# A change to a kernel

A Trainium2 kernel in raw Bass. Each change is traced through the code before it is run; then its result is given, and at the end why.

## The inputs

From the reference program:

~~~python
kernel_name = 'mk_decoder_preln_d4_seqx_r8_21dc7b'
~~~

The reference program's inputs, by name, type and shape:

~~~text
x: float32 [2, 512, 128]
ctx_768: float32 [2, 77, 96]
mask_BxS2_bf1: bool [2, 77]
mask_BxS2_bk0: bool [2, 77]
L0_attn_c_attn_kernel: float32 [384, 128]
L0_attn_c_attn_bias: float32 [384]
L0_attn_c_proj_kernel: float32 [128, 128]
L0_attn_c_proj_bias: float32 [128]
L0_xattn_g_norm: float32 [128]
L0_xattn_null_kv: float32 [2, 64]
L0_xattn_Wq: float32 [128, 1024]
L0_xattn_Wkv: float32 [96, 2048]
L0_xattn_Wout: float32 [1024, 128]
L0_xattn_g_out: float32 [128]
L0_ffn_Wr: float32 [128, 8]
L0_ffn_br: float32 [8]
L0_ffn_W1: float32 [8, 128, 512]
L0_ffn_b1: float32 [8, 512]
L0_ffn_W2: float32 [8, 512, 128]
L0_ffn_b2: float32 [8, 128]
L1_attn_Wq: float32 [128, 16, 64]
L1_attn_Wkv_down: float32 [128, 32]
L1_attn_Wk_up: float32 [32, 16, 64]
L1_attn_Wv_up: float32 [32, 16, 64]
L1_attn_Wout: float32 [16, 64, 128]
L1_xattn_ln_x_g: float32 [96]
L1_xattn_ln_x_b: float32 [96]
L1_xattn_ln_l_g: float32 [128]
L1_xattn_ln_l_b: float32 [128]
L1_xattn_qn_g: float32 [64]
L1_xattn_kn_g: float32 [64]
L1_xattn_Wq: float32 [128, 128]
L1_xattn_Wkv: float32 [256, 96]
L1_xattn_Wlkv: float32 [256, 128]
L1_xattn_Wo: float32 [128, 128]
L1_xattn_bo: float32 [128]
L1_ffn_w_gate: int32 [384, 128]
L1_ffn_w_up: int32 [384, 128]
L1_ffn_w_down: int32 [128, 384]
L2_attn_w_qkv: float32 [384, 128]
L2_attn_w_proj: float32 [128, 128]
L2_attn_b_proj: float32 [128]
L2_xattn_Wq: float32 [128, 128]
L2_xattn_bq: float32 [128]
L2_xattn_Wk: float32 [96, 128]
L2_xattn_bk: float32 [128]
L2_xattn_Wv: float32 [96, 128]
L2_xattn_bv: float32 [128]
L2_xattn_Wo: float32 [128, 128]
L2_xattn_bo: float32 [128]
L2_ffn_norm_weight: float32 [128]
L2_ffn_router_weight: float32 [16, 128]
L2_ffn_router_bias: float32 [16]
L2_ffn_fc1_weight: float32 [16, 512, 128]
L2_ffn_fc1_bias: float32 [16, 512]
L2_ffn_fc2_weight: float32 [16, 128, 512]
L2_ffn_fc2_bias: float32 [16, 128]
L3_attn_conv_w: float32 [128, 4]
L3_attn_Wq: float32 [128, 64]
L3_attn_Wkg: float32 [128, 64]
L3_attn_Wv: float32 [128, 128]
L3_attn_Wg: float32 [128, 128]
L3_attn_bg: float32 [128]
L3_attn_Wout: float32 [128, 128]
L3_attn_aug_balance: float32 [64]
L3_xattn_w_q: float32 [128, 128]
L3_xattn_b_q: float32 [128]
L3_xattn_w_k: float32 [96, 128]
L3_xattn_b_k: float32 [128]
L3_xattn_w_v: float32 [96, 128]
L3_xattn_b_v: float32 [128]
L3_xattn_w_o: float32 [128, 128]
L3_xattn_b_o: float32 [128]
L3_ffn_Wq: float32 [16, 128, 64]
L3_ffn_Wk: float32 [16, 128, 64]
L3_ffn_Wv: float32 [16, 8, 128, 64]
L3_ffn_Wo: float32 [16, 8, 64, 128]
L3_ffn_Wsel_v: float32 [16, 8, 128]
L3_ffn_Wsel_o: float32 [16, 8, 128]
L3_ffn_ln1_g: float32 [128]
L3_ffn_ln1_b: float32 [128]
L3_ffn_ln2_g: float32 [128]
L3_ffn_ln2_b: float32 [128]
L3_ffn_W1: float32 [128, 512]
L3_ffn_b1: float32 [512]
L3_ffn_W2: float32 [512, 128]
L3_ffn_b2: float32 [128]
~~~

## The kernel

This version passes the check below. Parts that the changes do not touch are left out, as marked.

~~~python
from contextlib import ExitStack
import numpy as np
import concourse.bass as bass
import concourse.mybir as mybir
from concourse.alu_op_type import AluOpType as ALU
ACT = mybir.ActivationFunctionType
AX = mybir.AxisListType
F32 = mybir.dt.float32
BF16 = mybir.dt.bfloat16
I32 = mybir.dt.int32
U8 = mybir.dt.uint8
U32 = mybir.dt.uint32
P = 128
B, S = 2, 512
T = B * S
NT = T // P
NQ = S // P
SC, DC = 77, 96
# ... lines 19 to 36 left out
        self.before_scores, self.after = before_scores or {}, after or {}
# ... lines 38 to 41 left out
def wait(eng, sem, value):
    if isinstance(value, int) and value <= 0:
        return
    eng.wait_ge(sem, value)
# ... lines 46 to 52 left out
def item(m, name, bank, times=1):
    m.items[name] = (bank, m.used[bank])
    m.used[bank] += times
def fill(m, pe, name, k=0):
    bank, base = m.items[name]
    wait(pe, m.emptied[bank], base + k)
# ... lines 59 to 62 left out
    bank, base = m.items[name]
# ... lines 64 to 68 left out
    bank, base = m.items[name]
# ... lines 70 to 93 left out
def turn_tensor(nc, pe, m, name):
    for j in range(2):
        m.turns_pe += 1
        pe.wait_ge(m.xn_ready, m.turns_pe)
        bank = fill(m, pe, f"{name}{j}")
        for t in range(4):
            last = nc.tensor.transpose(bank[:, t * P:(t + 1) * P], m.xn[:, 4 * j + t, :], m.ident[:, :])
# ... lines 101 to 103 left out
        bank = read(m, act, f"{name}{j}")
# ... lines 105 to 111 left out
def attend_tensor(nc, pe, m, a, before=None):
    for k in range(a.steps if a else LAG + NQ):
        if a:
# ... lines 115 to 117 left out
            wait(pe, m.exp_done, a.n0 + k - 3)
# ... lines 119 to 126 left out
        if c:
            u, qt = divmod(j, NQ)
            pe.wait_ge(m.probs_ready, c.n0 + j + 1)
            wait(pe, m.turned_taken[j % 2], c.half0 + j // 2)
            for kt in range(c.keys(qt) // P):
                last = nc.tensor.transpose(m.ps[4 + j % 2][:, kt * P:(kt + 1) * P],
                                           m.p[:, j % 4, kt * P:(kt + 1) * P], m.ident[:, :])
            last.then_inc(m.turned_ready, 1)
# ... lines 135 to 144 left out
def attend_vector(nc, dve, m, a, before=None):
# ... lines 146 to 162 left out
def attend_scalar(nc, act, m, a, before=None):
    def take(out, in_):
        return nc.scalar.activation(out, in_, ACT.Copy)
    for k in range(a.steps if a else SCALAR_TAKES):
        if a:
# ... lines 168 to 170 left out
            wait(act, m.turned_ready, a.n0 + k - 3)
            wait(act, m.rsum_ready, a.n0 + k - 3)
# ... lines 173 to 178 left out
def take_turned(copy, eng, m, a, j):
    u, qt = divmod(j, NQ)
    nb = a.keys(qt) // P
    eng.wait_ge(m.turned_ready, a.n0 + j + 1)
# ... lines 183 to 212 left out
        for bank in range(2):
# ... lines 214 to 218 left out
def turn_bank(pe, m, use):
    bank, uses, _ = use
    wait(pe, m.quad_taken[bank], uses)
    return m.ps[T_BANKS[bank]]
def turn_filled(eng, m, use):
    bank, _, count = use
    eng.wait_ge(m.quad_turned, count + 1)
    return m.ps[T_BANKS[bank]]
def quad_tensor(nc, pe, m, a, q, k, values, q_ready, v_ready, project):
    for i in range(SETS + 2):
        if i < SETS:
            b, j, qt = quad_set(i)
            q_ready(pe, b, j, qt)
            wait(pe, m.quad_exp, GROUP * (a.sets0 + i) + 3 - S_BANKS + 1 if i else GROUP * a.sets0)
# ... lines 233 to 240 left out
        if 0 <= n < SETS:
            for kt in range(n % NQ + 1):
                bank = turn_bank(pe, m, a.turn[n, kt])
                for g in range(GROUP):
                    if kt == 0:
                        pe.wait_ge(m.quad_exp, GROUP * (a.sets0 + n) + g + 1)
                    last = nc.tensor.transpose(bank[:, g * P:(g + 1) * P], m.quad_p[:, n % 2, g, kt * P:(kt + 1) * P],
                                               m.ident[:, :])
                last.then_inc(m.quad_turned, 1)
        n = i - 2
        if 0 <= n < SETS:
# ... lines 252 to 263 left out
            if a.ends_group(n):
                nc.tensor.matmul(m.ps[O_BANK][:, 0:P], m.zeros[:, :], m.ident[:, :], start=False, stop=True,
# ... lines 266 to 268 left out
                for t in range(NQ):
                    last = nc.tensor.matmul(bank[:, t * P:(t + 1) * P], m.quad_wide[:, group % 2, t, :], m.ident[:, :],
# ... lines 271 to 275 left out
def quad_take(copy, eng, m, a, n, kt):
    wait(eng, m.quad_values, a.sets0 + n - 1)
    bank = turn_filled(eng, m, a.turn[n, kt])
    copy(m.quad_pt[:, n % 2, kt, :], bank).then_inc(m.quad_taken[a.turn[n, kt][0]], 1)
def quad_scalar(nc, act, m, a, sum_column, take_output, take_ahead):
    def copy(out, in_):
        return nc.scalar.activation(out, in_, ACT.Copy)
# ... lines 283 to 315 left out
def quad_vector(nc, dve, m, a, invert, scale_output, before=None):
# ... lines 317 to 319 left out
        if before and i in before:
# ... lines 321 to 369 left out
def complete(nc, pe, m, name):
    for j in range(2):
        nc.tensor.matmul(m.ps[6 + j][:, 0:P], m.zeros[:, :], m.ident[:, :], start=False, stop=True,
# ... lines 373 to 375 left out
        bank = fill(m, pe, f"{name}{j}")
# ... lines 377 to 388 left out
        bank = read(m, dve, f"{name}{j}")
# ... lines 390 to 394 left out
def l0_attn_scalar(nc, act, m):
# ... lines 396 to 403 left out
    def take_output(b):
        bank = read(m, act, f"l0ao{b}")
        nc.scalar.activation(m.o_t[:, b * S:(b + 1) * S], bank[:, :], ACT.Copy).then_inc(emptied(m, f"l0ao{b}"), 1)
# ... lines 407 to 418 left out
        bank = read(m, dve, f"l0v{j}")
# ... lines 420 to 442 left out
def cross_tensor(nc, pe, m, a):
    nk, units = a.nk, cross_units()
    for k in range(XSTEPS + 6):
        if k < XSTEPS:
            b, half, qt = units[k]
            wait(pe, m.negmax_ready, a.s0 + k - 1)
# ... lines 449 to 452 left out
        if 0 <= j < XSTEPS:
            b, half, qt = units[j]
            pe.wait_ge(m.probs_ready, a.s0 + j + 1)
            wait(pe, m.cross_taken, a.x0 + j)
            for h in range(8):
                last = nc.tensor.transpose(m.ps[4 + h // 4][0:nk, (h % 4) * P:(h % 4 + 1) * P],
                                           m.xp[:, j % 3, h * nk:(h + 1) * nk], m.ident[:, :])
            last.then_inc(m.turned_ready, 1)
        j = k - 3 - (NQ - 1)
        if j >= 0:
            b, half, i = units[j]
            if i == 0:
                pe.wait_ge(m.cross_taken, a.x0 + j + NQ)
            a.values(pe, b, half, i)
def cross_vector(nc, dve, m, a):
# ... lines 468 to 470 left out
    for k in range(XSTEPS + 1):
        if k < XSTEPS:
            dve.wait_ge(m.scores_ready, a.s0 + k + 1)
            wait(dve, m.turned_ready, a.s0 + k - 2)
            scores = m.psum[:, 2 * (k % 2):2 * (k % 2) + 2, 0:4 * nk].rearrange("p g (h k) -> p g h k", k=nk)
            to = view(m.xp[:, k % 3, 0:8 * nk])
# ... lines 477 to 482 left out
        if j >= 0:
            dve.wait_ge(m.exp_done, a.s0 + j + 1)
            sums = m.xsum[:, 8 * j:8 * j + 8]
            m.dve.done(nc.vector.tensor_reduce(sums, m.xp[:, j % 3, 0:8 * nk].rearrange("p (h k) -> p h k", k=nk),
                                               AX.X, ALU.add))
            wait(dve, m.probs_ready, a.s0 + j - 1)
# ... lines 489 to 491 left out
def cross_scalar(nc, act, m, a):
    nk, units = a.nk, cross_units()
    for k in range(XSTEPS + 2):
        if k < XSTEPS:
            act.wait_ge(m.negmax_ready, a.s0 + k + 1)
            pr = m.xp[:, k % 3, 0:8 * nk]
            nc.scalar.activation(pr, pr, ACT.Exp).then_inc(m.exp_done, 1)
        j = k - 2
        if j >= 0:
            b, half, qt = units[j]
            act.wait_ge(m.turned_ready, a.s0 + j + 1)
            if b > 0 and qt == 0:
                a.unit_done(act, b - 1, half)
            nc.scalar.activation(m.xpt[0:nk, half, :, qt * P:(qt + 1) * P],
                                 m.psum[0:nk, 4:6, :].rearrange("p g (h q) -> p (g h) q", q=P),
                                 ACT.Copy).then_inc(m.cross_taken, 1)
def cross_gpsimd(nc, pool, m, a):
    nk = a.nk
    for k in range(XSTEPS):
        pool.wait_ge(m.rsum_ready, a.s0 + k + 1)
        pr = m.xp[:, k % 3, 0:8 * nk].rearrange("p (h k) -> p h k", k=nk)
# ... lines 513 to 516 left out
        bank = fill(m, pe, f"{name}{j}")
# ... lines 518 to 521 left out
def turn_back_tensor(nc, pe, m, name, turn):
    for j in range(2):
        copied(m, pe, f"{name}{j}")
        bank = fill(m, pe, f"{turn}{j}")
        for t in range(4):
            last = nc.tensor.transpose(bank[:, t * P:(t + 1) * P], m.y_t[:, (4 * j + t) * P:(4 * j + t + 1) * P],
                                       m.ident[:, :])
# ... lines 529 to 531 left out
        bank = read(m, act, f"{name}{j}")
# ... lines 533 to 536 left out
def l0_cross_tensor(nc, pe, m):
    w, a = m.w["l0x"], L0X
    nk = a.nk
    a.s0, a.x0 = m.steps0["l0x"], m.cross0["l0x"]
# ... lines 541 to 543 left out
        bank = fill(m, pe, f"l0xk{g}")
# ... lines 545 to 548 left out
        bank = fill(m, pe, f"l0xv{n}")
# ... lines 550 to 555 left out
        bank = fill(m, pe, f"l0xq{n}")
# ... lines 557 to 572 left out
        bank = fill(m, pe, name)
# ... lines 574 to 585 left out
def l0_cross_scalar(nc, act, m):
    w, a = m.w["l0x"], L0X
    a.s0, a.x0 = m.steps0["l0x"], m.cross0["l0x"]
    nk = a.nk
    act.wait_ge(m.keys_zero, 1)
    for g in range(NPAIR):
        bank = read(m, act, f"l0xk{g}")
        for e in range(2):
            at = (2 * g + e) * nk
            last = nc.scalar.activation(m.keys_own[64 * e:64 * e + 64, :, at:at + SC],
                                        bank[64 * e:64 * e + 64, 0:B * SC].rearrange("p (b k) -> p b k", k=SC), ACT.Copy)
        last.then_inc(emptied(m, f"l0xk{g}"), 1)
    turn_scalar(nc, act, m, "l0xn", scale=w["g_norm"])
    for g in range(NPAIR):
        bank = read(m, act, f"l0xq{2 * g}")
        nc.scalar.activation(m.wide[:, g, 0:S], bank[:, :], ACT.Copy,
# ... lines 602 to 605 left out
def l0_cross_vector(nc, dve, m):
    w, a = m.w["l0x"], L0X
    a.s0, a.x0 = m.steps0["l0x"], m.cross0["l0x"]
# ... lines 609 to 622 left out
        bank = read(m, dve, f"l0xv{n}")
# ... lines 624 to 628 left out
        bank = read(m, dve, f"l0xq{2 * g + 1}")
# ... lines 630 to 633 left out
        bank = read(m, dve, f"l0xo{n}")
# ... lines 635 to 641 left out
        bank = read(m, dve, f"l0xz{j}")
# ... lines 643 to 651 left out
def l0_cross_gpsimd(nc, pool, m):
    a = L0X
    a.s0 = m.steps0["l0x"]
# ... lines 655 to 684 left out
def l0_ffn_tensor(nc, pe, m):
# ... lines 686 to 689 left out
    bank = fill(m, pe, "l0fr")
# ... lines 691 to 694 left out
    for j in range(2):
        bank = fill(m, pe, f"l0fg{j}")
        for t in range(4):
            last = nc.tensor.transpose(bank[0:E0, t * P:(t + 1) * P], m.gates[:, 4 * j + t, :], m.ident[:, :])
# ... lines 699 to 702 left out
        bank = fill(m, pe, f"l0fy{j}")
# ... lines 704 to 728 left out
def l0_ffn_scalar(nc, act, m):
# ... lines 730 to 734 left out
    for j in range(2):
        bank = read(m, act, f"l0fg{j}")
        nc.scalar.activation(m.gate_t[0:E0, j * S:(j + 1) * S], bank[0:E0, :], ACT.Copy).then_inc(emptied(m, f"l0fg{j}"), 1)
    h0 = m.h0["l0f"]
    def one_pass(i):
        for k in range(16):
            s, fc = k // 8, k // 2 % 4
            act.wait_ge(m.hidden_ready, h0 + 16 * i + k + 1)
            wait(act, m.hidden_used, h0 + 16 * i + k - 3)
# ... lines 744 to 755 left out
    bank = read(m, dve, "l0fr")
# ... lines 757 to 824 left out
        bank = fill(m, pe, f"{name}{j}", USES[name].projection(2 * r + s) + what)
# ... lines 826 to 834 left out
def pair_project_scalar(nc, act, m, name, r, s, what, scale):
    for j in range(2):
        bank = read(m, act, f"{name}{j}", USES[name].projection(2 * r + s) + what)
        if what == 0:
            last = nc.scalar.activation(m.pair_q[s][:, j * S:(j + 1) * S], bank[:, :], ACT.Copy, scale=scale)
        elif what == 1:
            for e in range(2):
                last = nc.scalar.activation(m.pair_k[64 * e:64 * e + 64, s, e, j * S:(j + 1) * S],
                                            bank[64 * e:64 * e + 64, :], ACT.Copy)
        else:
            last = nc.scalar.activation(m.pair_v[s][:, 4 * j:4 * j + 4, :],
                                        bank[:, :].rearrange("p (t d) -> p t d", d=P), ACT.Copy)
# ... lines 847 to 851 left out
    after = next_pair(r, s)
# ... lines 853 to 893 left out
        bank = read(m, dve, f"{name}{b}", USES[name].output(2 * r + s))
        to = m.wide[:, bass.ds(2 * r + s, 1), b * S:(b + 1) * S].rearrange("p o n -> p (o n)")
        nc.vector.tensor_scalar(to, bank[:, :], 1.0, None, ALU.mult).then_inc(emptied(m, f"{name}{b}"), 1)
    def make(r, s, before=None):
# ... lines 898 to 912 left out
    bank = fill(m, pe, "l1aa0")
# ... lines 914 to 917 left out
    bank = fill(m, pe, "l1aw0")
# ... lines 919 to 926 left out
        bank = fill(m, pe, f"l1al{j}")
        nc.tensor.matmul(bank[:, :], w["down"], m.xn_t[:, j * S:(j + 1) * S], start=True,
                         stop=True).then_inc(filled(m, f"l1al{j}"), 1)
    bank = fill(m, pe, "l1at0")
# ... lines 931 to 953 left out
        bank, uses, _ = a.share[group]
# ... lines 955 to 958 left out
def l1_attn_scalar(nc, act, m):
    a = m.quad["l1a"]
    bank = read(m, act, "l1aa0")
    nc.scalar.activation(m.lat_q, bank, ACT.Copy, scale=64 ** -0.5).then_inc(emptied(m, "l1aa0"), 1)
    bank = read(m, act, "l1aw0")
    nc.scalar.activation(m.lat_out, bank, ACT.Copy).then_inc(emptied(m, "l1aw0"), 1)
    turn_scalar(nc, act, m, "l1an")
    for j in range(2):
        bank = read(m, act, f"l1al{j}")
        nc.scalar.activation(m.latent_t[:, j * S:(j + 1) * S], bank, ACT.Copy).then_inc(emptied(m, f"l1al{j}"), 1)
    bank = read(m, act, "l1aq0")
    nc.scalar.activation(m.latent_q[:, 0, 0:S], bank, ACT.Copy).then_inc(emptied(m, "l1aq0"), 1)
    def take_output(group):
        b, r = divmod(group, GROUP)
        bank = read(m, act, f"l1ao{group}")
        nc.scalar.activation(m.wide[:, r, b * S:(b + 1) * S], bank, ACT.Copy).then_inc(emptied(m, f"l1ao{group}"), 1)
    def take_ahead(group):
        b, r = divmod(group, GROUP)
        bank = turn_filled(act, m, a.ahead[group])
        nc.scalar.activation(m.latent_q[:, r, b * S:(b + 1) * S], bank, ACT.Copy).then_inc(
            m.quad_taken[a.ahead[group][0]], 1)
    quad_scalar(nc, act, m, a, lambda g, b, j, qt: m.quad_sum[:, b, qt, 4 * j + g:4 * j + g + 1], take_output, take_ahead)
    copy_out_scalar(nc, act, m, "l1ay", m.y_t)
def l1_attn_vector(nc, dve, m):
    a = m.quad["l1a"]
    norm_to_turn(nc, dve, m, m.x)
    bank = read(m, dve, "l1at0")
    nc.vector.tensor_copy(m.v[:, :, 0:LATENT], bank[:, 0:NT * LATENT].rearrange("p (t c) -> p t c", c=LATENT)).then_inc(
        emptied(m, "l1at0"), 1)
    def invert(group):
        b, r = divmod(group, GROUP)
        return nc.vector.reciprocal(m.quad_share[:, b, :, 4 * r:4 * r + 4], m.quad_sum[:, b, :, 4 * r:4 * r + 4])
    def scale_output(group, bank):
        b, r = divmod(group, GROUP)
        to = m.wide[:, r, b * S:(b + 1) * S]
        return nc.vector.tensor_tensor(to, to, bank, ALU.mult)
    quad_vector(nc, dve, m, a, invert, scale_output)
    add_to_x(nc, dve, m, "l1az")
def l1_attn_gpsimd(nc, pool, m):
    norm_gpsimd(nc, pool, m)
    nc.gpsimd.memset(m.pair_k[:, :, :, :], 0.0).then_inc(m.pair_zero, 1)
    def shares(group):
        b, r = divmod(group, GROUP)
        return m.quad_share[:, b, :, 4 * r:4 * r + 4]
    quad_gpsimd(nc, pool, m, m.quad["l1a"], 2 * GROUP, shares)
RMS_EPS = 1e-8
ALLK = S + SC
def l1_cross_units():
    return [(b, h, qt) for b in range(B) for h in range(2) for qt in range(NQ)]
def l1_cross_tensor(nc, pe, m):
    w = m.w["l1x"]
    pe.wait_ge(m.loaded["l1x"], 16)
    turn_tensor(nc, pe, m, "l1xn")
    turned(m, pe, "l1xn")
    tokens_tensor(nc, pe, m, "l1xq", m.xn_t, w["wq"])
    tokens_tensor(nc, pe, m, "l1xk", m.xn_t, w["wlk"])
    tokens_tensor(nc, pe, m, "l1xv", m.xn_t, w["wlv"])
    pe.wait_ge(m.context_normed, 1)
    bank = fill(m, pe, "l1xc0")
    for b in range(B):
        last = nc.tensor.transpose(bank[0:DC, b * SC:(b + 1) * SC], m.context[:, b, :], m.ident[0:SC, 0:SC])
    last.then_inc(filled(m, "l1xc0"), 1)
    copied(m, pe, "l1xc0")
    for b in range(B):
        bank = fill(m, pe, f"l1xd{b}")
        nc.tensor.matmul(bank[0:SC, 0:2 * P], m.context_norm_t[0:DC, b * SC:(b + 1) * SC], w["wkv"][0:DC, :], start=True,
                         stop=True).then_inc(filled(m, f"l1xd{b}"), 1)
    pe.wait_ge(m.rms_done, 1)
    for name, src in (("l1xqt", m.q_tok), ("l1xkt", m.k_tok)):
        for j in range(2):
            bank = fill(m, pe, f"{name}{j}")
            for t in range(4):
                last = nc.tensor.transpose(bank[:, t * P:(t + 1) * P], src[:, 4 * j + t, :], m.ident[:, :])
            last.then_inc(filled(m, f"{name}{j}"), 1)
    bank = fill(m, pe, "l1xct0")
    for b in range(B):
        last = nc.tensor.transpose(bank[:, b * SC:(b + 1) * SC], m.context_kv[0:SC, b, 0:P], m.ident[0:SC, 0:SC])
    last.then_inc(filled(m, "l1xct0"), 1)
    for name in ("l1xqt0", "l1xqt1", "l1xkt0", "l1xkt1", "l1xct0"):
        copied(m, pe, name)
    pe.wait_ge(m.low_row_ready, 1)
    s0, x0, units = m.steps0["l1x"], m.cross0["l1x"], l1_cross_units()
    for k in range(XSTEPS + 3):
        if k < XSTEPS:
            b, h, qt = units[k]
            pe.wait_ge(m.exp_done, s0 + k - 1)
            q = m.q_t[:, b * S + qt * P:b * S + (qt + 1) * P]
            nc.tensor.matmul(m.ps[2 * (k % 2)], q, m.pair_k[:, 0, h, b * S:(b + 1) * S], start=True, stop=True)
            bank = m.ps[2 * (k % 2) + 1]
            nc.tensor.matmul(bank[:, 0:SC], q, m.pair_k[:, 1, h, b * SC:(b + 1) * SC], start=True, stop=False)
            nc.tensor.matmul(bank[:, 0:SC], m.ones_bf[0:1, :], m.low_row[0:1, b * SC:(b + 1) * SC], start=False,
                             stop=True).then_inc(m.scores_ready, 1)
# ... lines 1051 to 1061 stand in the diff
            pe.wait_ge(m.cross_taken, x0 + j + 1)
            pe.wait_ge(m.tail_taken, j + 1)
            bank = fill(m, pe, f"l1xo{b}")
            for n in range(NQ + 1):
                for h in range(2):
                    hd = slice(64 * h, 64 * h + 64)
                    if n < NQ:
                        nc.tensor.matmul(bank[hd, :], m.v[:, b * NQ + n, hd], m.pt[:, 2 * b + h, n, :], start=n == 0,
                                         stop=False, skip_group_check=True)
                    else:
                        last = nc.tensor.matmul(bank[hd, :], m.context_kv[0:SC, b, P + 64 * h:P + 64 * h + 64],
                                                m.tail_pt[0:SC, 2 * b + h, :], start=False, stop=True,
                                                skip_group_check=True)
            last.then_inc(filled(m, f"l1xo{b}"), 1)
    project_out_tensor(nc, pe, m, "l1xo", "l1xy", w["wo"])
def l1_cross_scalar(nc, act, m):
    w = m.w["l1x"]
    act.wait_ge(m.loaded["l1x"], 16)
    act.wait_ge(m.pair_zero, 1)
    turn_scalar(nc, act, m, "l1xn", scale=w["ln_l_g"], bias=w["ln_l_b"])
    for name, dst in (("l1xq", m.q_tok), ("l1xk", m.k_tok), ("l1xv", m.v)):
        for j in range(2):
            bank = read(m, act, f"{name}{j}")
            nc.scalar.activation(dst[:, 4 * j:4 * j + 4, :], bank[:, :].rearrange("p (t d) -> p t d", d=P),
                                 ACT.Copy).then_inc(emptied(m, f"{name}{j}"), 1)
    bank = read(m, act, "l1xc0")
    nc.scalar.activation(m.context_norm_t[0:DC, :], bank[0:DC, 0:B * SC], ACT.Copy).then_inc(emptied(m, "l1xc0"), 1)
    for b in range(B):
        bank = read(m, act, f"l1xd{b}")
        nc.scalar.activation(m.context_kv[0:SC, b, :], bank[0:SC, 0:2 * P], ACT.Copy).then_inc(emptied(m, f"l1xd{b}"), 1)
    act.wait_ge(m.rms_ready, 1)
    nc.scalar.activation(m.rms[:, :], m.rms[:, :], ACT.Sqrt).then_inc(m.rms_inverted, 1)
    for j in range(2):
        bank = read(m, act, f"l1xqt{j}")
        nc.scalar.activation(m.q_t[:, j * S:(j + 1) * S], bank[:, :], ACT.Copy,
                             scale=w["qn_g"]).then_inc(emptied(m, f"l1xqt{j}"), 1)
    for j in range(2):
        bank = read(m, act, f"l1xkt{j}")
        for h in range(2):
            own = slice(64 * h, 64 * h + 64)
            last = nc.scalar.activation(m.pair_k[own, 0, h, j * S:(j + 1) * S], bank[own, :], ACT.Copy,
                                        scale=w["kn_g"][own, :])
        last.then_inc(emptied(m, f"l1xkt{j}"), 1)
    bank = read(m, act, "l1xct0")
    for h in range(2):
        own = slice(64 * h, 64 * h + 64)
        last = nc.scalar.activation(m.pair_k[own, 1, h, 0:B * SC], bank[own, 0:B * SC], ACT.Copy, scale=w["kn_g"][own, :])
    last.then_inc(emptied(m, "l1xct0"), 1)
    s0, x0, units = m.steps0["l1x"], m.cross0["l1x"], l1_cross_units()
    for k in range(XSTEPS + 2):
        if k < XSTEPS:
            act.wait_ge(m.negmax_ready, s0 + k + 1)
            act.wait_ge(m.turned_ready, s0 + k - 2)
            nc.scalar.activation(m.xp[:, k % 3, 0:ALLK], scores_of(m, k), ACT.Exp, bias=m.negmax[:, k % 4:k % 4 + 1],
                                 accum_out=m.sum[:, k % 4:k % 4 + 1]).then_inc(m.exp_done, 1)
        j = k - 2
        if j >= 0:
# ... lines 1119 to 1128 stand in the diff
    nc.vector.memset(m.rms[:, :], 1.0)
    d.done(norm_vector(nc, dve, m, m.x, m.xn))
    norm_to_turn(nc, dve, m, m.xn)
    for b in range(B):
        last = nc.vector.bn_stats(m.stats[0:SC, b, :], m.context[:, b, :])
    d.done(last)
    for b in range(B):
        last = nc.vector.bn_aggr(m.moments[0:SC, b, :], m.stats[0:SC, b, :])
    d.done(last)
    nc.vector.tensor_scalar(m.var[0:SC, 0:B], m.moments[0:SC, 0:B, 1], 1e-5, None, ALU.add).then_inc(m.var_ready, 1)
    m.norms += 1
    dve.wait_ge(m.rstd_ready, m.norms)
    for b in range(B):
        last = nc.vector.tensor_scalar(m.context[:, b, :], m.context[:, b, :], m.moments[0:SC, b, 0:1], m.rstd[0:SC, b:b + 1],
                                       ALU.subtract, ALU.mult)
    d.done(last)
    each = lambda row: row[0:SC, :].rearrange("p (o d) -> p o d", o=1).broadcast_to([SC, B, DC])
    d.done(nc.vector.tensor_tensor(m.context[:, :, :], m.context[:, :, :], each(w["ln_x_g"]), ALU.mult))
    nc.vector.tensor_tensor(m.context[:, :, :], m.context[:, :, :], each(w["ln_x_b"]), ALU.add).then_inc(m.context_normed, 1)
    nc.vector.tensor_copy(m.low_row[0:1, :], m.mask_low[0:1, B * SC:2 * B * SC]).then_inc(m.low_row_ready, 1)
    heads = lambda ap: ap.rearrange("p t (h d) -> p (t h) d", d=64)
    for name, src, at in (("l1xq", m.q_tok, 0), ("l1xk", m.k_tok, 2 * NT)):
        for j in range(2):
            copied(m, dve, f"{name}{j}")
        d.done(nc.vector.tensor_tensor(m.squares, src, src, ALU.mult))
        d.done(nc.vector.tensor_reduce(m.rms[:, at:at + 2 * NT], heads(m.squares), AX.X, ALU.add))
    for b in range(B):
        copied(m, dve, f"l1xd{b}")
    ck = m.context_kv[0:SC, :, 0:P]
    d.done(nc.vector.tensor_tensor(m.squares[0:SC, 0:B, :], ck, ck, ALU.mult))
    d.done(nc.vector.tensor_reduce(m.rms[0:SC, 4 * NT:4 * NT + 2 * B], heads(m.squares[0:SC, 0:B, :]), AX.X, ALU.add))
    d.done(nc.vector.tensor_scalar(m.rms[:, :], m.rms[:, :], 1.0 / 64, RMS_EPS ** 2, ALU.mult, ALU.max))
    nc.vector.reciprocal(m.rms[:, :], m.rms[:, :]).then_inc(m.rms_ready, 1)
    dve.wait_ge(m.rms_inverted, 1)
    q_r = m.rms[:, 0:2 * NT]
    d.done(nc.vector.tensor_scalar(q_r, q_r, float(64 ** -0.5), None, ALU.mult))
    spread = lambda ap, n: ap.rearrange("p (t o) -> p t o", o=1).broadcast_to([ap.shape[0], n, 64])
    nc.vector.tensor_tensor(heads(m.q_tok), heads(m.q_tok), spread(q_r, 2 * NT), ALU.mult)
    nc.vector.tensor_tensor(heads(m.k_tok), heads(m.k_tok), spread(m.rms[:, 2 * NT:4 * NT], 2 * NT), ALU.mult)
    ckh = ck.rearrange("p b (h d) -> p b h d", d=64)
    nc.vector.tensor_tensor(ckh, ckh, m.rms[0:SC, 4 * NT:4 * NT + 2 * B].rearrange("p (b h o) -> p b h o", h=2, o=1)
                            .broadcast_to([SC, B, 2, 64]), ALU.mult).then_inc(m.rms_done, 1)
# ... lines 1171 to 1176 stand in the diff
                                    negate=True).then_inc(m.negmax_ready, 1)
        j = k - 1
        if 0 <= j < XSTEPS:
            dve.wait_ge(m.exp_done, s0 + j + 1)
            nc.vector.reciprocal(m.rsum[:, j % 4:j % 4 + 1], m.sum[:, j % 4:j % 4 + 1]).then_inc(m.rsum_ready, 1)
# ... lines 1182 to 1192 stand in the diff
        norm_gpsimd(nc, pool, m)
F1 = 384
INT_SCALE = 1.0 / 127.0
def l1_cross_sync(nc, sp, m, dram):
    sp.wait_ge(m.hidden_used, 8 * E0)
    sp.dma_start(m.ints[:, :], dram["ints"]).then_inc(m.ints_in, 16)
def l1_ffn_tensor(nc, pe, m):
    turn_tensor(nc, pe, m, "l1fn")
    turned(m, pe, "l1fn")
    pe.wait_ge(m.ints_cast, 1)
    n = F1 // P
    part = lambda what, c: m.cast_w[:, what * F1 + c * P:what * F1 + (c + 1) * P]
    for k in range(2 * n + 1):
        if k < 2 * n:
            c, j = divmod(k, 2)
            wait(pe, m.swiglu_done, k - 1)
            for what in range(2):
                last = nc.tensor.matmul(m.ps[2 * (k % 2) + what], part(what, c), m.xn_t[:, j * S:(j + 1) * S], start=True,
                                        stop=True)
            last.then_inc(m.swiglu_ready, 1)
        q = k - 1
        if q >= 0:
            c, j = divmod(q, 2)
            pe.wait_ge(m.swiglu_done, q + 1)
            bank = fill(m, pe, f"l1fy{j}") if c == 0 else m.ps[6 + j]
            last = nc.tensor.matmul(bank, part(2, c), m.hidden[:, q % 4, :], start=c == 0, stop=c == n - 1,
                                    skip_group_check=True)
            last.then_inc(filled(m, f"l1fy{j}") if c == n - 1 else m.swiglu_added, 1)
    turn_back_tensor(nc, pe, m, "l1fy", "l1fz")
def l1_ffn_scalar(nc, act, m):
    act.wait_ge(m.ints_in, 16)
    act.wait_ge(m.stage_done, 5)
    nc.scalar.activation(m.cast_w, m.ints[:, :], ACT.Copy, scale=float(INT_SCALE)).then_inc(m.ints_cast, 1)
    turn_scalar(nc, act, m, "l1fn")
    for k in range(2 * F1 // P):
        act.wait_ge(m.swiglu_ready, k + 1)
        wait(act, m.swiglu_added, k - 3)
        nc.scalar.activation(m.hidden[:, k % 4, :], m.ps[2 * (k % 2)], ACT.Silu).then_inc(m.swiglu_silu, 1)
    copy_out_scalar(nc, act, m, "l1fy", m.y_t)
def l1_ffn_vector(nc, dve, m):
    norm_to_turn(nc, dve, m, m.x)
    for k in range(2 * F1 // P):
        h, up = m.hidden[:, k % 4, :], m.ps[2 * (k % 2) + 1]
        dve.wait_ge(m.swiglu_silu, k + 1)
        nc.vector.tensor_tensor(h, h, up, ALU.mult).then_inc(m.swiglu_done, 1)
    add_to_x(nc, dve, m, "l1fz")
def one_norm_gpsimd(nc, pool, m):
    norm_gpsimd(nc, pool, m)
def l2_attn_tensor(nc, pe, m):
    w = m.w["l2a"]
    pe.wait_ge(m.loaded["l2a"], 16)
    turn_tensor(nc, pe, m, "l2an")
    turned(m, pe, "l2an")
    for name, wt in (("l2aq", w["wq"]), ("l2ak", w["wk"])):
        for j in range(2):
            bank = fill(m, pe, f"{name}{j}")
            nc.tensor.matmul(bank[:, :], wt, m.xn_t[:, j * S:(j + 1) * S], start=True,
                             stop=True).then_inc(filled(m, f"{name}{j}"), 1)
    tokens_tensor(nc, pe, m, "l2av", m.xn_t, w["wv"])
    for name in ("l2aq", "l2ak", "l2av"):
        for j in range(2):
            copied(m, pe, f"{name}{j}")
    def values(pe, b, qt):
        bank = fill(m, pe, f"l2ao{b}") if qt == 0 else m.ps[6 + b]
        for kt in range(NQ):
            last = nc.tensor.matmul(bank[:, qt * P:(qt + 1) * P], m.pt[:, b, kt, qt * P:(qt + 1) * P],
                                    m.v[:, b * NQ + kt, :], start=kt == 0, stop=kt == NQ - 1)
        if qt == NQ - 1:
            last.then_inc(filled(m, f"l2ao{b}"), 1)
    a = Attention(m.steps0["l2a"], m.half0["l2a"], steps=B * NQ, group=1, keys=lambda qt: S,
                        q=lambda u, qt: m.q_t[:, u * S + qt * P:u * S + (qt + 1) * P],
                        k=lambda u, keys: m.k_t[:, u * S:(u + 1) * S], values=values)
    attend_tensor(nc, pe, m, a)
    attend_tensor(nc, pe, m, None, a)
    project_out_tensor(nc, pe, m, "l2ao", "l2ay", w["wo"])
def l2_attn_scalar(nc, act, m):
    turn_scalar(nc, act, m, "l2an")
    for name, dst, scale in (("l2aq", m.q_t, float(np.float32(1.0) / np.sqrt(np.float32(P // H)))), ("l2ak", m.k_t, 1.0)):
        for j in range(2):
            bank = read(m, act, f"{name}{j}")
            nc.scalar.activation(dst[:, j * S:(j + 1) * S], bank[:, :], ACT.Copy,
                                 scale=scale).then_inc(emptied(m, f"{name}{j}"), 1)
    for j in range(2):
        bank = read(m, act, f"l2av{j}")
        nc.scalar.activation(m.v[:, 4 * j:4 * j + 4, :], bank[:, :].rearrange("p (t d) -> p t d", d=P),
                             ACT.Copy).then_inc(emptied(m, f"l2av{j}"), 1)
# ... lines 1279 to 1282 left out
    for b in range(B):
        bank = read(m, act, f"l2ao{b}")
        nc.scalar.activation(m.o_t[:, b * S:(b + 1) * S].rearrange("p (h q) -> p q h", q=NQ),
                             bank[:, :].rearrange("p (q h) -> p q h", q=NQ), ACT.Copy).then_inc(emptied(m, f"l2ao{b}"), 1)
# ... lines 1287 to 1297 left out
def narrow_cross(stage, clip=None):
    a = Cross(SC, clip)
    def start(m):
        a.s0, a.x0, a.v0 = m.steps0[stage], m.cross0[stage], m.values0[stage]
        return m.w[stage]
    def tensor(nc, pe, m):
        w = start(m)
        pe.wait_ge(m.loaded[stage], 16)
        bank = fill(m, pe, f"{stage}k0")
        nc.tensor.matmul(bank[:, 0:B * SC], w["wk"][0:DC, :], m.context_t[0:DC, :], start=True,
                         stop=True).then_inc(filled(m, f"{stage}k0"), 1)
        bank = fill(m, pe, f"{stage}v0")
# ... lines 1310 to 1337 left out
        if clip:
# ... lines 1339 to 1342 left out
            nc.tensor.transpose(bank[0:1, P:2 * P], m.number[:, 0:1], m.ident[:, :]).then_inc(filled(m, f"{stage}g0"), 1)
# ... lines 1344 to 1352 left out
        bank = read(m, act, f"{stage}k0")
# ... lines 1354 to 1380 left out
        bank = read(m, dve, f"{stage}v0")
# ... lines 1382 to 1424 left out
def l2_ffn_tensor(nc, pe, m):
# ... lines 1426 to 1430 left out
        bank = fill(m, pe, f"l2fr{j}")
        nc.tensor.matmul(bank[0:E2, :], w["router"], m.xn_t[:, j * S:(j + 1) * S], start=True,
                         stop=True).then_inc(filled(m, f"l2fr{j}"), 1)
    for name, src in (("l2fl0", m.logits), ("l2fp0", m.places)):
# ... lines 1435 to 1439 left out
        bank = fill(m, pe, name)
        for t in range(NT):
            last = nc.tensor.transpose(bank[:, t * E2:(t + 1) * E2], src[0:E2, t * P:(t + 1) * P], m.ident[0:E2, 0:E2])
# ... lines 1443 to 1475 left out
    for n in range(2 * NT):
        t, j = divmod(n, 2)
        pe.wait_ge(m.weighted_ready, NT)
        bank = fill(m, pe, f"l2fw{n}")
        for g in range(4):
            last = nc.tensor.transpose(bank[:, g * P:(g + 1) * P], m.weighted[:, t, (4 * j + g) * P:(4 * j + g + 1) * P],
                                       m.ident[:, :])
# ... lines 1483 to 1487 left out
        bank = fill(m, pe, f"l2fy{j}")
# ... lines 1489 to 1493 left out
def l2_ffn_scalar(nc, act, m):
# ... lines 1495 to 1498 left out
        bank = read(m, act, f"l2fr{j}")
# ... lines 1500 to 1503 left out
    for j in range(2):
        bank = read(m, act, f"l2fx{j}")
        nc.scalar.activation(m.chosen_t[:, j * S:(j + 1) * S], bank, ACT.Copy).then_inc(emptied(m, f"l2fx{j}"), 1)
# ... lines 1507 to 1511 left out
    for n in range(0, 2 * NT, 2):
        take_weighted(lambda out, in_: nc.scalar.activation(out, in_, ACT.Copy), act, m, n)
# ... lines 1514 to 1516 left out
    bank = read(m, eng, f"l2fw{n}")
# ... lines 1518 to 1555 left out
    bank = read(m, dve, "l2fl0")
# ... lines 1557 to 1561 left out
    bank = read(m, dve, "l2fp0")
# ... lines 1563 to 1601 left out
        bank = read(m, dve, f"l2fz{j}")
# ... lines 1603 to 1636 left out
        bank = fill(m, pe, f"l3ap{t}")
# ... lines 1638 to 1642 left out
def l3_attn_scalar(nc, act, m):
# ... lines 1644 to 1648 left out
    for t in range(NT):
        bank = read(m, act, f"l3ap{t}")
        nc.scalar.activation(m.wide[:, t, 0:QKVG], bank[:, 0:QKVG], ACT.Copy).then_inc(emptied(m, f"l3ap{t}"), 1)
# ... lines 1652 to 1732 left out
    past, both = m.gla_past[:, :, :], m.v[:, 0:2, :].rearrange("p a (b n) -> p (a b) n", n=H * DK)
# ... lines 1734 to 1799 left out
        bank = fill(m, pe, f"l3fs{n}")
# ... lines 1801 to 1838 left out
        bank = fill(m, pe, f"l3fy{j}")
# ... lines 1840 to 1880 left out
def l3_ffn_scalar(nc, act, m):
# ... lines 1882 to 1891 left out
    for n in range(3, MIXES * NPAIR, 4):
# ... lines 1893 to 1895 left out
        for e in range(E3):
            one = (2 * pair + h) * E3 + e
            last = nc.scalar.activation(mixed[:, 3, :, e], m.ps[n % MIX_BANKS].rearrange("p (d e) -> p d e", e=E3)[:, :, e],
                                        ACT.Copy, scale=gates[:, t, 0, one:one + 1])
        last.then_inc(m.mixed_by_act, 1)
    for n in range(2 * GROUPS3):
        q, j = divmod(n, 2)
        bank = read(m, act, f"l3fg{n}")
        nc.scalar.activation(m.gate_rows[:, q, j * S:(j + 1) * S], bank, ACT.Copy).then_inc(emptied(m, f"l3fg{n}"), 1)
# ... lines 1905 to 1922 left out
        bank = read(m, dve, f"l3fs{n}")
# ... lines 1924 to 1983 left out
        use, added = PAIR3.projection(2 * r + s) + what, 6 * (2 * r + s)
# ... lines 1985 to 2129 left out
def build(nc, shapes, dram, out):
    m = Core()
    with ExitStack() as ctx:
# ... lines 2133 to 2136 left out
        m.psum = ctx.enter_context(nc.psum_tensor("psum", [P, 8, S], F32))
        m.ps = [m.psum[:, b, :] for b in range(8)]
# ... lines 2139 to 2153 left out
        m.xp = m.p[:, :, :].rearrange("p a s -> p (a s)")[:, 0:3 * 8 * (SC + 1)].rearrange("p (n s) -> p n s", n=3)
# ... lines 2155 to 2183 left out
        m.tail_pt = m.wide[:, 4:8, 0:S]
# ... lines 2185 to 2238 left out
        m.ident = sb("ident", [P, P])
# ... lines 2240 to 2256 left out
        m.consts = [("ident", m.ident[:, :]), ("future", m.wide[:, 2, 0:P]),
# ... lines 2258 to 2304 left out
        m.turned_ready = sem("turned_ready")
# ... lines 2306 to 2316 left out
        m.cross_taken = sem("cross_taken")
# ... lines 2318 to 2344 left out
        m.tail_taken = sem("tail_taken")
# ... lines 2346 to 2391 left out
        def _(act):
            act.wait_ge(m.consts_in, 16 * m.n_consts)
            nc.scalar.activation(m.ident_bf[:, :], m.ident[:, :], ACT.Copy).then_inc(m.consts_cast, 1)
            nc.scalar.activation(m.future_bf[:, :], m.wide[:, 2, 0:P], ACT.Copy).then_inc(m.consts_cast, 1)
            nc.scalar.activation(m.select[:, :, :], m.wide[:, 0:2, :].rearrange("p a (e o) -> p (a e) o", o=P),
                                 ACT.Copy).then_inc(m.consts_cast, 1)
# ... lines 2398 to 2507 left out
def constants():
# ... lines 2509 to 2516 left out
    return {
        "select": select.reshape(P, 16, P),
        "ident": np.eye(P, dtype=np.float32),
# ... lines 2520 to 2555 left out
~~~

## The check

Each version is built for the chip and then run in the instruction-level simulator with its race detector on. The run must end, and the outputs must be finite and agree with the reference within bounds. A version can fail by a data race, a semaphore race, a deadlock, NaN or inf, wrong values, a read of memory that it has not written, or a refusal by the build. The simulator fills memory that was never written with NaN and refuses most reads of bytes that still belong to an earlier tile.

## Change 1, to the kernel above

~~~diff
--- before.py
+++ after.py
@@ -1051,11 +1051,11 @@
         j = k - 2
         if 0 <= j < XSTEPS:
             pe.wait_ge(m.probs_ready, s0 + j + 1)
-            pe.wait_ge(m.cross_taken, x0 + j)
+            pe.wait_ge(m.cross_taken, x0 + j - 1)
+            for n in range(NQ):
+                nc.tensor.transpose(turned_of(m, j)[:, n * P:(n + 1) * P], m.xp[:, j % 3, n * P:(n + 1) * P], m.ident[:, :])
             wait(pe, m.tail_taken, j)
-            for n in range(NQ):
-                nc.tensor.transpose(m.ps[4][:, n * P:(n + 1) * P], m.xp[:, j % 3, n * P:(n + 1) * P], m.ident[:, :])
-            nc.tensor.transpose(m.ps[5][0:SC, 0:P], m.xp[:, j % 3, S:ALLK], m.ident[:, :]).then_inc(m.turned_ready, 1)
+            nc.tensor.transpose(m.ps[TAIL_BANK][0:SC, 0:P], m.xp[:, j % 3, S:ALLK], m.ident[:, :]).then_inc(m.turned_ready, 1)
         j = k - 3
         if j >= 0 and (j + 1) % (2 * NQ) == 0:
             b = j // (2 * NQ)
@@ -1119,10 +1119,13 @@
             b, h, qt = units[j]
             act.wait_ge(m.turned_ready, s0 + j + 1)
             nc.scalar.activation(m.pt[:, 2 * b + h, :, qt * P:(qt + 1) * P],
-                                 m.ps[4].rearrange("p (b q) -> p b q", q=P), ACT.Copy).then_inc(m.cross_taken, 1)
+                                 turned_of(m, j).rearrange("p (b q) -> p b q", q=P), ACT.Copy).then_inc(m.cross_taken, 1)
     copy_out_scalar(nc, act, m, "l1xo", m.o_t)
 def scores_of(m, k):
     return m.psum[:, 2 * (k % 2):2 * (k % 2) + 2, :].rearrange("p g s -> p (g s)")[:, 0:ALLK]
+def turned_of(m, j):
+    return m.ps[4 + j % 2]
+TAIL_BANK = 7
 def l1_cross_vector(nc, dve, m):
     w, d = m.w["l1x"], m.dve
     dve.wait_ge(m.loaded["l1x"], 16)
@@ -1171,6 +1174,11 @@
     d.done(nc.vector.tensor_tensor(m.x[:, :, :], m.x[:, :, :], over_tiles(w["bo"]), ALU.add))
     s0, units = m.steps0["l1x"], l1_cross_units()
     for k in range(XSTEPS + 3):
+        j = k - 3
+        if j >= 0:
+            b, h, qt = units[j]
+            dve.wait_ge(m.turned_ready, s0 + j + 1)
+            nc.vector.tensor_copy(m.tail_pt[0:SC, 2 * b + h, qt * P:(qt + 1) * P], m.ps[TAIL_BANK][0:SC, 0:P]).then_inc(m.tail_taken, 1)
         if k < XSTEPS:
             dve.wait_ge(m.scores_ready, s0 + k + 1)
             nc.vector.tensor_reduce(m.negmax[:, k % 4:k % 4 + 1], scores_of(m, k), AX.X, ALU.max,
@@ -1182,11 +1190,6 @@
             dve.wait_ge(m.rsum_ready, s0 + j + 1)
             pr = m.xp[:, j % 3, 0:ALLK]
             nc.vector.tensor_scalar(pr, pr, m.rsum[:, j % 4:j % 4 + 1], None, ALU.mult).then_inc(m.probs_ready, 1)
-        j = k - 3
-        if j >= 0:
-            b, h, qt = units[j]
-            dve.wait_ge(m.turned_ready, s0 + j + 1)
-            nc.vector.tensor_copy(m.tail_pt[0:SC, 2 * b + h, qt * P:(qt + 1) * P], m.ps[5][0:SC, 0:P]).then_inc(m.tail_taken, 1)
     add_to_x(nc, dve, m, "l1xy")
 def l1_cross_gpsimd(nc, pool, m):
     for _ in range(3):
~~~

### Trace

1. Hunks in order.
 - PE loop: the `cross_taken` wait drops from `x0 + j` to `x0 + j - 1`. The four probability transposes move ahead of `wait(pe, m.tail_taken, j)` and go to `turned_of(m, j)`, bank 4 or 5. The tail transpose moves from bank 5 to `TAIL_BANK`, bank 7.
 - ACT loop: the copy into `m.pt` reads `turned_of(m, j)`.
 - New names: `turned_of` returns `m.ps[4 + j % 2]`, and `TAIL_BANK = 7`. Both are module-level and resolve at call time.
 - DVE loop, added: the tail copy of j = k-3 now stands at the head of the trip and reads bank 7.
 - DVE loop, removed: the same block at the end of the trip, with its `turned_ready` wait.

2. Counts. The units are B·2·NQ = 16, so XSTEPS should be 16. PE and DVE run k = 0..18 and ACT runs k = 0..17. `turned_ready` gains 1 per j, on the tail transpose. `cross_taken` gains 1 per ACT copy, and `tail_taken` gains 1 per DVE copy. No increment is added or lost.

3. Is bank 4 or 5 free when PE overwrites it?
 - Transpose j writes bank 4 + j%2, whose last user in the loop is j-2.
 - After copies 0..j-2, `cross_taken` is x0 + j - 1, exactly the value waited for.
 - At j=2 the wait is x0+1, so copy 0 has left bank 4. At j=9 it is x0+8, so copy 7 has left bank 5. At j=15 it is x0+14, so copy 13 has left bank 5.
 - ACT may read bank 4 while PE fills bank 5. These are different banks, and the Trainium skill's PSUM page confines collisions to one bank and quadrant.
 - At j=0 and j=1 the waits are x0-1 and x0, which prove nothing about this stage's projections. Those are covered in step 5.

4. Does ACT read finished data? It waits for `turned_ready >= s0 + j + 1`. That increment rides on the tail transpose, issued after the four. PE writes land in issue order by the skill's account of the TensorE queue, so the increment covers the four transposes as well. The bank is a [128, 512] fp32 view, reshaped to (b q) with q=128, as before. The shape matches `m.pt[:, 2b+h, :, 128 columns]`.

5. Who used banks 4, 5 and 7 before the loop?
 - PE passes `copied` for `l1xqt0`, `l1xqt1`, `l1xkt0`, `l1xkt1` and `l1xct0`.
 - The ACT reads of `l1xq`, `l1xk`, `l1xv`, `l1xc0` and `l1xd` stand earlier in ACT's program than the `l1xct0` copy. ACT is strict FIFO, so with that last copy complete the earlier PSUM reads have been made.
 - DVE in this stage reads no PSUM item before its loop in the printed lines. The previous stage's `add_to_x` stands before it on DVE, and `rms_done` comes later still.
 - Whichever of these items sits in bank 7, its reader is finished before j=0.

6. Bank 7 inside the loop.
 - Tail transpose j follows `wait(pe, m.tail_taken, j)`, so copies 0..j-1 are done. At j=0 the helper skips the wait, and step 5 covers the bank. At j=8 it needs 8, and at j=15 it needs 15.
 - DVE reads after `turned_ready >= s0 + j + 1`.
 - The write is [77, 128] fp32, 512 bytes per partition, inside one bank and starting at partition 0. A PE write to PSUM and a DVE read of PSUM are both legal.

7. Does bank 7 collide with the outputs `l1xo{b}`? The lines that place these items are left out.
 - Group b=0 runs at k=10, after tail transpose j=8 was written in that same trip. PE then waits only for `tail_taken` 8, meaning tails 0..7. If `l1xo0` sat in bank 7, its matmuls would overwrite tail 8 before DVE reads it.
 - If `l1xo0` sits in bank 6 and `l1xo1` in bank 7, group 0 leaves bank 7 alone. Group 1 runs at k=18, j=15, after `tail_taken >= 16`. Every tail has then been read, and no tail transpose follows.
 - Printed lines of sibling stages show the placement 6+index: `fill(m, pe, f"l2ao{b}") if qt == 0 else m.ps[6 + b]`, `m.ps[6 + j]` for `l1fy{j}`, and `m.ps[6 + j]` in `complete`. Nothing printed puts an index-0 output in bank 7. The question stays open for `l1xo` itself, with the siblings pointing to the harmless case.
 - Bank 6 with `l1xo0` is held until `copy_out_scalar` after the ACT loop, and no loop transpose touches bank 6.

8. Accumulation bits for `l1xo1` in bank 7. The transposes leave bits set on some columns. Each half of the output opens with `start=n == 0` over its 64 partitions and full width. By the skill's zero-region rule this clears the two quadrants it writes and overwrites them. No stale tail is added. The fill's `emptied[7]` base does not count tail uses, and step 7's `tail_taken` wait supplies that order.

9. Does the DVE move make a cycle?
 - DVE trip k first needs turn k-3, issued in PE trip k-1.
 - That needs probabilities k-3 (DVE trip k-2), copies up to k-5 (ACT trip k-3), and tails up to k-4 (DVE trip k-1). All are earlier.
 - Scores k-1 precede it on PE and need exps up to k-3, from ACT trip k-3.
 - Trip 3: DVE wants turn 0; PE trip 2 wants probs 0, made in DVE trip 1. It flows.
 - Trip 10: DVE copies tail 7 first, from PE trip 9. PE at its trip 10 wants tail 7 and ACT copy 7. That copy stands in ACT trip 9 after exp 9, which needs the reduce of DVE trip 9 and turn 6. It flows.
 - Trip 18: DVE wants turn 15 from PE trip 17, which needs tails 0..14, the last in DVE trip 17. PE trip 18 then gets 16 tails and 16 copies.
 - ACT trip k wants turn k-2, in PE trip k. That wants tail k-3, the first DVE work of trip k, and probs k-2 from DVE trip k-1. No loop of waits forms.

10. Waits lost with the moved block.
 - Exp k overwrites `xp[k % 3]` after `turned_ready >= s0 + k - 2`, so turn k-3 has read it, tail included. This line is unchanged.
 - `negmax[k % 4]` is rewritten at k. DVE in trip k-1 waited for exp k-2, so exp k-4 is done.
 - `sum` and `rsum` keep their order, since the tail copy touches neither.
 - Name `j` is reassigned to k-1 before its next use, and the score reduction uses only k.
 - `tail_pt` is written in the same slots. PE reads it after `tail_taken >= j + 1`, which covers tails 0..7 and 0..15.

11. Weighing. Banks 4 and 5 alternate with the correct lag, the DVE move only brings a copy earlier, and no wait cycle appears. The riskiest access is the tail transpose into bank 7 beside `l1xo{b}`. It is closed by `pe.wait_ge(m.tail_taken, j + 1)` provided `l1xo{b}` sits in 6+b, as the sibling stages suggest. The forecast is a pass, with the unseen placement as the remaining risk.

Verdict before the run: it passes the check (chance of passing: 86 in 100).

### Result

The version passed the check. It also gave the right result on a Trainium2 chip.

## Why change 1 passed

A near version failed with a data race:

~~~text
PsumBankConflict: PSUM bank conflict (core 0): PE WRITE(psum) and the earlier DVE READ(psum) both use PSUM bank 7, partitions 0-31, and nothing orders them: the earlier instruction is DVE instruction #799 and engine PE is only synchronized with DVE instructions through #798.
Prior Instruction I-5014 : DVE TensorCopy wait:S[turned_ready]>=17 out=[dt.float32@wide_set+4096:[[8192, 77], [1, 128]]] in=[dt.float32@psum_set+3584:[[4096, 77], [1, 128]]]  update:S[tail_taken]++1
[cut]
~~~

From that version to this one:

~~~diff
--- before.py
+++ after.py
@@ -1053,8 +1053,8 @@
             pe.wait_ge(m.probs_ready, s0 + j + 1)
             pe.wait_ge(m.cross_taken, x0 + j - 1)
-            wait(pe, m.tail_taken, j - 1)
             for n in range(NQ):
                 nc.tensor.transpose(turned_of(m, j)[:, n * P:(n + 1) * P], m.xp[:, j % 3, n * P:(n + 1) * P], m.ident[:, :])
-            nc.tensor.transpose(tail_of(m, j), m.xp[:, j % 3, S:ALLK], m.ident[:, :]).then_inc(m.turned_ready, 1)
+            wait(pe, m.tail_taken, j)
+            nc.tensor.transpose(m.ps[TAIL_BANK][0:SC, 0:P], m.xp[:, j % 3, S:ALLK], m.ident[:, :]).then_inc(m.turned_ready, 1)
         j = k - 3
         if j >= 0 and (j + 1) % (2 * NQ) == 0:
@@ -1126,6 +1126,5 @@
 def turned_of(m, j):
     return m.ps[4 + j % 2]
-def tail_of(m, j):
-    return m.ps[7][0:SC, j % 2 * P:(j % 2 + 1) * P]
+TAIL_BANK = 7
 def l1_cross_vector(nc, dve, m):
     w, d = m.w["l1x"], m.dve
@@ -1180,5 +1179,5 @@
             b, h, qt = units[j]
             dve.wait_ge(m.turned_ready, s0 + j + 1)
-            nc.vector.tensor_copy(m.tail_pt[0:SC, 2 * b + h, qt * P:(qt + 1) * P], tail_of(m, j)).then_inc(m.tail_taken, 1)
+            nc.vector.tensor_copy(m.tail_pt[0:SC, 2 * b + h, qt * P:(qt + 1) * P], m.ps[TAIL_BANK][0:SC, 0:P]).then_inc(m.tail_taken, 1)
         if k < XSTEPS:
             dve.wait_ge(m.scores_ready, s0 + k + 1)
~~~

The place that could most easily have broken is bank 7, where PE writes tail j and DVE reads it out. `wait(pe, m.tail_taken, j)` keeps it right: tails 0..j-1 have been copied before tail transpose j starts.

The near version waited for only `j - 1` and used two 128-column slices of the same bank, `m.ps[7][0:SC, j % 2 * P:(j % 2 + 1) * P]`. Its message shows a DVE TensorCopy with `turned_ready>=17`, source offset 3584 = 7 × 512 (bank 7, column 0) and destination offset 4096, which is likely slot 0, column 0 of `tail_pt`. That makes it the copy of j=0, with s0 = 16. The PE write is likely tail transpose j=1: its count was 0, so the helper skipped the wait.

The slices do not overlap, but the Trainium skill's PSUM page on bank collisions states the rule by bank and 32-partition quadrant, disjoint columns included. The message agrees: bank 7, partitions 0-31.

The probability transposes may run one copy ahead because `turned_of` alternates whole banks, `4 + j % 2`, under `pe.wait_ge(m.cross_taken, x0 + j - 1)`. ACT copy j-1 and PE transposes j are then in different banks.

The trace in hindsight. The forecast was right. Step 6 decided it, counting that tail transpose j follows copies 0..j-1. Step 3 did the same for banks 4 and 5.

Step 7 rested on left-out lines: the bank of `l1xo{b}` was inferred from sibling stages. At k=10 tail 8 is written before the group for b=0, with only tails 0..7 known to be taken, so the doubt was real. The pass settles that this placement does no harm in the checked run, without printing the bank. Step 2's 16 units were also inferred; they follow from B = 2, two halves and NQ = 4, with XSTEPS itself not printed. The wait order of step 9 is borne out by the run ending.

To carry over. When a PSUM hand-off from PE to another engine is double-buffered, check that the two buffers are in different banks (or different 32-partition quadrants). If they are disjoint columns of one bank and quadrant, the writer must still wait for the previous read.
